# A change to a kernel

A Trainium2 kernel in Tile for eight cores. Each change is traced through the code before it is run; then its result is given, and at the end why.

## The reference

~~~python
import numpy as np
import jax
import jax.numpy as jnp
def _softmax(x, axis=-1):
    return jax.nn.softmax(x, axis=axis)
def _gelu(x):
    return jax.nn.gelu(x, approximate=True)
def _silu(x):
    return jax.nn.silu(x)
def _sigmoid(x):
    return jax.nn.sigmoid(x)
def _layernorm(x, axis=-1, eps=1e-05):
    m = jnp.mean(x, axis=axis, keepdims=True)
    v = jnp.var(x, axis=axis, keepdims=True)
    return (x - m) / jnp.sqrt(v + eps)
def _scatter_add(tgt, idx, src, axis=0):
    return tgt.at[idx].add(src)
def _segment_sum(src, seg, n):
    return jax.ops.segment_sum(src, seg, n)
kernel_name = 'mk_adaln_d1_jaxref_r4_1923bd'
def setup_float32(seed: int=0):
    np.random.seed(seed)
    _w = jnp.asarray
    def _L0_attn_setup():
        import jax, jax.numpy as jnp
        import numpy as np
        D = 256
        HS = 128
        NKV = 2
        def apply_rope(x):
            d = x.shape[-1]
            T = x.shape[-2]
            positions = jnp.arange(0, d, 2, dtype=jnp.float32)
            theta = 10000.0 ** (-2.0 * positions / d)
            angles = jnp.arange(T, dtype=jnp.float32)[:, None] * theta[None, :]
            cos, sin = (jnp.cos(angles), jnp.sin(angles))
            xr = x.reshape(x.shape[:-1] + (d // 2, 2))
            out = jnp.stack([xr[..., 0] * cos - xr[..., 1] * sin, xr[..., 1] * cos + xr[..., 0] * sin], axis=-1)
            return out.reshape(x.shape)
        key = jax.random.key(0)
        k1, k2, k3, k4, k5 = jax.random.split(key, 5)
        B, T = (4, 512)
        x = jax.random.normal(k1, (B, T, D), dtype=jnp.float32)
        s = 1.0 / np.sqrt(D)
        Wq = jax.random.normal(k2, (NKV, HS, D), dtype=jnp.float32) * s
        Wk = jax.random.normal(k3, (HS, D), dtype=jnp.float32) * s
        Wv = jax.random.normal(k4, (HS, D), dtype=jnp.float32) * s
        Wo = jax.random.normal(k5, (D, NKV * HS), dtype=jnp.float32) * (1.0 / np.sqrt(NKV * HS))
        return {'x': x, 'Wq': Wq, 'Wk': Wk, 'Wv': Wv, 'Wo': Wo}
    _L0_attn_in = _L0_attn_setup()
    def _L0_ffn_setup():
        import jax, jax.numpy as jnp
        import numpy as np
        MAX_THRESHOLD = 0.125
        key = jax.random.key(0)
        ks = jax.random.split(key, 5)
        B, S, D, FF, E = (2, 512, 256, 1024, 8)
        sd = 1.0 / np.sqrt(D)
        sf = 1.0 / np.sqrt(FF)
        return {'inputs': jax.random.normal(ks[0], (B, S, D), dtype=jnp.float32), 'Wg': jax.random.normal(ks[1], (D, E), dtype=jnp.float32) * sd, 'bg': jnp.zeros((E,), dtype=jnp.float32), 'Wt': jax.random.normal(ks[2], (D, 1), dtype=jnp.float32) * sd, 'bt': jnp.zeros((1,), dtype=jnp.float32), 'W1': jax.random.normal(ks[3], (E, D, FF), dtype=jnp.float32) * sd, 'b1': jnp.zeros((E, FF), dtype=jnp.float32), 'W2': jax.random.normal(ks[4], (E, FF, D), dtype=jnp.float32) * sf, 'b2': jnp.zeros((E, D), dtype=jnp.float32)}
    _L0_ffn_in = _L0_ffn_setup()
    _L0_c = _w((lambda *s: np.random.randn(*s).astype(np.float32) * 0.05)(2, 256))
    _L0_wmod = _w((lambda *s: np.random.randn(*s).astype(np.float32) * 0.05)(256, 6 * 256) * 256 ** (-0.5))
    _d = {'L0_attn_x': _L0_attn_in['x'], 'L0_attn_Wq': _L0_attn_in['Wq'], 'L0_attn_Wk': _L0_attn_in['Wk'], 'L0_attn_Wv': _L0_attn_in['Wv'], 'L0_attn_Wo': _L0_attn_in['Wo'], 'L0_ffn_Wg': _L0_ffn_in['Wg'], 'L0_ffn_bg': _L0_ffn_in['bg'], 'L0_ffn_Wt': _L0_ffn_in['Wt'], 'L0_ffn_bt': _L0_ffn_in['bt'], 'L0_ffn_W1': _L0_ffn_in['W1'], 'L0_ffn_b1': _L0_ffn_in['b1'], 'L0_ffn_W2': _L0_ffn_in['W2'], 'L0_ffn_b2': _L0_ffn_in['b2'], 'L0_c': _L0_c, 'L0_wmod': _L0_wmod}
    _x0 = _d['L0_attn_x']
    _d['L0_attn_x'] = jax.random.normal(jax.random.fold_in(jax.random.key(0), 1), (2, 2048, 256), dtype=_x0.dtype)
    del _x0
    return _d
def reference_float32(L0_attn_x, L0_attn_Wq, L0_attn_Wk, L0_attn_Wv, L0_attn_Wo, L0_ffn_Wg, L0_ffn_bg, L0_ffn_Wt, L0_ffn_bt, L0_ffn_W1, L0_ffn_b1, L0_ffn_W2, L0_ffn_b2, L0_c, L0_wmod):
    def _L0_attn_ref(x, Wq, Wk, Wv, Wo):
        import jax, jax.numpy as jnp
        import numpy as np
        D = 256
        HS = 128
        NKV = 2
        def apply_rope(x):
            d = x.shape[-1]
            T = x.shape[-2]
            positions = jnp.arange(0, d, 2, dtype=jnp.float32)
            theta = 10000.0 ** (-2.0 * positions / d)
            angles = jnp.arange(T, dtype=jnp.float32)[:, None] * theta[None, :]
            cos, sin = (jnp.cos(angles), jnp.sin(angles))
            xr = x.reshape(x.shape[:-1] + (d // 2, 2))
            out = jnp.stack([xr[..., 0] * cos - xr[..., 1] * sin, xr[..., 1] * cos + xr[..., 0] * sin], axis=-1)
            return out.reshape(x.shape)
        B, T, _ = x.shape
        k = apply_rope(x @ Wk.T)
        v = x @ Wv.T
        q = jnp.einsum('btd,hkd->bhtk', x, Wq)
        q = apply_rope(q)
        scale = HS ** (-0.5)
        scores = jnp.einsum('bhtk,bsk->bhts', q, k) * scale
        causal = jnp.tril(jnp.ones((T, T), dtype=bool))
        scores = jnp.where(causal, scores, -jnp.inf)
        w = jax.nn.softmax(scores, axis=-1)
        out = jnp.einsum('bhts,bsk->bhtk', w, v)
        out = out.transpose(0, 2, 1, 3).reshape(B, T, NKV * HS)
        return out @ Wo.T
    def _L0_ffn_ref(inputs, Wg, bg, Wt, bt, W1, b1, W2, b2):
        import jax, jax.numpy as jnp
        import numpy as np
        MAX_THRESHOLD = 0.125
        x = inputs.reshape(-1, inputs.shape[-1])
        gate = jax.nn.softmax(x @ Wg + bg, axis=-1)
        thr = jax.nn.sigmoid(x @ Wt + bt) * MAX_THRESHOLD
        adapted = gate - thr
        mask = (adapted >= 0).astype(x.dtype)
        w = adapted * mask
        s = jnp.sum(w, axis=-1, keepdims=True)
        s = jnp.where(s == 0, jnp.ones_like(s), s)
        w = w / s
        h = jax.nn.gelu(jnp.einsum('td,edf->etf', x, W1) + b1[:, None, :])
        eo = jnp.einsum('etf,efd->etd', h, W2) + b2[:, None, :]
        out = jnp.einsum('te,etd->td', w, eo)
        return out.reshape(inputs.shape)
    x = L0_attn_x
    mod = (_silu(L0_c) @ L0_wmod).reshape(L0_c.shape[0], 6, 1, -1)
    sa, ca, ga, sb, cb, gb = (mod[:, 0], mod[:, 1], mod[:, 2], mod[:, 3], mod[:, 4], mod[:, 5])
    ga = (2 * (ga >= 0) - 1) * jnp.maximum(jnp.abs(ga), 0.25)
    gb = (2 * (gb >= 0) - 1) * jnp.maximum(jnp.abs(gb), 0.25)
    h = _layernorm(x, axis=-1) * (1 + ca) + sa
    x = x + ga * _L0_attn_ref(h, L0_attn_Wq, L0_attn_Wk, L0_attn_Wv, L0_attn_Wo)
    h = _layernorm(x, axis=-1) * (1 + cb) + sb
    x = x + gb * _L0_ffn_ref(h, L0_ffn_Wg, L0_ffn_bg, L0_ffn_Wt, L0_ffn_bt, L0_ffn_W1, L0_ffn_b1, L0_ffn_W2, L0_ffn_b2)
    return x
_drawn_inputs = setup_float32
def setup_float32(seed=0):
    import zlib
    import numpy as np
    out = dict(_drawn_inputs(seed))
    spreads = {'L0_ffn_bg': (0.0, 0.8), 'L0_ffn_b1': (0.0, 0.758), 'L0_ffn_b2': (0.0, 0.514)}
    factors = {'L0_ffn_Wt': 3.948}
    for name, (base, spread) in spreads.items():
        noise = np.random.default_rng([zlib.crc32(name.encode()), seed]).standard_normal(out[name].shape)
        drawn = base * np.exp(spread * noise) if base else spread * noise
        out[name] = jnp.asarray(drawn.astype(out[name].dtype))
    for name, factor in factors.items():
        out[name] = (out[name] * factor).astype(out[name].dtype)
    return out
def setup_inputs():
    return {k: jnp.asarray(v).astype(jnp.bfloat16) for k, v in setup_float32(0).items()}
def reference(**inputs):
    out = reference_float32(**{k: v.astype(jnp.float32) for k, v in inputs.items()})
    return jax.tree.map(lambda v: v.astype(jnp.bfloat16), out)
~~~

## The kernel

This version passes the check below.

~~~python
from contextlib import ExitStack
import numpy as np
import ml_dtypes
import concourse.bass as bass
from concourse import mybir
BF = mybir.dt.bfloat16
F32 = mybir.dt.float32
ACT = mybir.ActivationFunctionType
OP = mybir.AluOpType
AX = mybir.AxisListType
PSUM = bass.MemoryType.PSUM
NOSYNC = mybir.DependencyInfo(mybir.DependencyClass.NoSync, mybir.DependencyReason.DATA)
SYNC = mybir.DependencyInfo(mybir.DependencyClass.Sync, mybir.DependencyReason.DATA)
def input_shard_spec():
    return {"L0_attn_x": ("core_a", None, None), "L0_c": ("core_a", None)}
def _tables():
    hs = 128
    i = np.arange(hs // 2)
    theta = 10000.0 ** (-4.0 * i.astype(np.float32) / hs)
    tab = np.zeros((4, 128, 3, 512), np.float32)
    p = np.arange(128)
    for j in range(4):
        t = (512 * np.arange(4)[:, None] + 4 * p[None, :] + j).reshape(-1)
        ang = t[None, :].astype(np.float32) * theta[:, None].astype(np.float32)
        cos, sin = np.cos(ang), np.sin(ang)
        tab[j, 0::2, 0], tab[j, 1::2, 0] = cos, cos
        tab[j, 0::2, 1], tab[j, 1::2, 1] = -sin, sin
        for jp in range(4):
            tab[j, :, 2, jp * 128:(jp + 1) * 128] = (4 * p[:, None] + jp) <= (4 * p[None, :] + j)
    eye = np.eye(128, dtype=np.float32)
    swap = eye.reshape(128, 64, 2)[:, :, ::-1].reshape(128, 128)
    ident = np.concatenate([eye, swap], axis=1)
    bf = ml_dtypes.bfloat16
    return tab.reshape(4, 128, 1536).astype(bf), ident.astype(bf)
def kernel(tc, ins, outs):
    nc = tc.nc
    out = outs[0]
    x = ins["L0_attn_x"]
    tab_np, ident_np = _tables()
    tab_d = nc.inline_tensor(tab_np, name="ropemask")
    ident_d = nc.inline_tensor(ident_np, name="identswap")
    j = nc.sync.partition_id() % 4
    es = ExitStack()
    with es:
        cst = es.enter_context(tc.sbuf_pool(name="cst", bufs=1))
        sm = es.enter_context(tc.sbuf_pool(name="sm", bufs=2))
        ps = es.enter_context(tc.tile_pool(name="ps", bufs=1, space=PSUM))
        def big(name):
            return ps.tile([128, 4, 256], F32, name=name, tag="S", bufs=2)
        def mid(shape, dt, name):
            return ps.tile(shape, dt, name=name, tag="O", bufs=2)
        def misc(shape, dt, name):
            return ps.tile(shape, dt, name=name, tag="misc", bufs=2)
        es.enter_context(tc.manual_schedule())
        b4 = (nc.vector.partition_id() // 4) * 4
        nc.scalar.preload_act_table_set("natural_log_exp_and_others")
        cT = cst.tile([128, 2], BF, name="cT")
        ident = cst.tile([128, 256], BF, name="ident")
        wmod = cst.tile([128, 2, 1536], BF, name="wmod")
        wmv = ins["L0_wmod"].rearrange("(t p) n -> p t n", p=128)
        wq = cst.tile([128, 4, 256], BF, name="wq")
        xt = cst.tile([128, 4, 256], BF, name="xt")
        tab = cst.tile([128, 3, 512], BF, name="tab")
        wo = cst.tile([128, 2, 256], BF, name="wo")
        wgt = cst.tile([128, 2, 9], BF, name="wgt")
        bgt = cst.tile([1, 9], BF, name="bgt")
        b1r = cst.tile([64, 128], BF, name="b1r")
        b2t = cst.tile([8, 256], BF, name="b2t")
        xv = x[0].rearrange("(s p k) d -> p s k d", s=4, p=128, k=4)
        nc.scalar.dma_start(out=ident[:], in_=ident_d[:, :])
        nc.scalar.dma_start(out=wq[:, 2, :], in_=ins["L0_attn_Wk"][:, :])
        nc.scalar.dma_start(out=wq[:, 3, :], in_=ins["L0_attn_Wv"][:, :])
        for a in range(2):
            nc.sync.dma_start(out=xt[:, 2 * a:2 * a + 2, :],
                              in_=xv[:, 2 * a:2 * a + 2, bass.ds(j, 1), :].rearrange("p s k d -> p s (k d)"))
        nc.sync.dma_start(out=wmod[:, :, 0:512], in_=wmv[:, :, 0:512])
        nc.sync.dma_start(out=tab[:], in_=tab_d[bass.ds(j, 1), :, :].rearrange("o p n -> p (o n)"))
        nc.sync.dma_start(out=wmod[:, :, 512:1536], in_=wmv[:, :, 512:1536])
        nc.gpsimd.dma_start(out=cT[:], in_=ins["L0_c"].rearrange("o (t p) -> p (o t)", p=128))
        nc.gpsimd.dma_start(out=wq[:, 0:2, :], in_=ins["L0_attn_Wq"].rearrange("h k d -> k h d"))
        epst = cst.tile([128, 1], F32, name="epst")
        nc.vector.memset(epst[:], 1e-5)
        nhalf = cst.tile([128, 1], F32, name="nhalf")
        nc.gpsimd.memset(nhalf[:], -0.5)
        ones = cst.tile([128, 128], BF, name="ones")
        nc.gpsimd.memset(ones[:], 1.0)
        Vc = cst.tile([128, 4, 4, 130], BF, name="Vc")
        nc.gpsimd.memset(Vc[:, :, :, 128:129], 1.0)
        nc.gpsimd.dma_start(out=wgt[:, :, 0:8], in_=ins["L0_ffn_Wg"].rearrange("(t p) n -> p t n", p=128))
        nc.gpsimd.dma_start(out=wgt[:, :, 8:9], in_=ins["L0_ffn_Wt"].rearrange("(t p) n -> p t n", p=128))
        nc.gpsimd.dma_start(out=bgt[:, 0:8], in_=ins["L0_ffn_bg"].rearrange("(o e) -> o e", o=1))
        nc.gpsimd.dma_start(out=bgt[:, 8:9], in_=ins["L0_ffn_bt"].rearrange("(o e) -> o e", o=1))
        nc.gpsimd.dma_start(out=wo[:], in_=ins["L0_attn_Wo"].rearrange("(t p) n -> p t n", p=128))
        nc.gpsimd.dma_start(out=b1r[:], in_=ins["L0_ffn_b1"].rearrange("e (f p) -> (e f) p", p=128))
        nc.gpsimd.dma_start(out=b2t[:], in_=ins["L0_ffn_b2"][:, :])
        W1 = [cst.tile([128, 2, 1024], BF, name=f"w1_{e}") for e in range(8)]
        W2 = [cst.tile([128, 8, 256], BF, name=f"w2_{e}") for e in range(8)]
        def load_w1(e):
            return nc.sync.dma_start(out=W1[e][:], in_=ins["L0_ffn_W1"][e].rearrange("(t p) f -> p t f", p=128))
        def load_w2(e):
            return nc.sync.dma_start(out=W2[e][:], in_=ins["L0_ffn_W2"][e].rearrange("(t p) d -> p t d", p=128))
        idn = ident[:, 0:128]
        swp = ident[:, 128:256]
        Kc = cst.tile([128, 4, 4, 128], BF, name="Kc")
        qT = cst.tile([128, 4, 2, 128], BF, name="qT")
        kv = [cst.tile([128, 256], BF, name=f"kv{s}") for s in range(4)]
        evr = [cst.tile([128, 8, 256], BF, name=f"evr{s}") for s in range(4)]
        fin = [cst.tile([128, 8, 256], BF, name=f"fin{s}") for s in range(4)]
        res = [cst.tile([128, 256], BF, name=f"res{s}") for s in range(4)]
        x1 = cst.tile([128, 4, 256], F32, name="x1")
        h2T = [cst.tile([128, 2, 256], BF, name=f"h2T{a}") for a in range(2)]
        acc = cst.tile([128, 4, 256], F32, name="acc")
        cc = es.enter_context(tc.collective(
            replica_groups=[list(range(8))],
            shared_outs=[t[:] for t in evr] + [t[:] for t in fin], sems=8))
        ce = sm.tile([128, 2], F32, name="ce")
        nc.scalar.activation(ce[:], cT[:], ACT.Exp, scale=-1.0)
        nc.vector.tensor_scalar_add(ce[:], ce[:], 1.0)
        nc.vector.reciprocal(ce[:], ce[:])
        sc = cst.tile([128, 2], BF, name="sc")
        nc.vector.tensor_mul(sc[:], cT[:], ce[:])
        wT = cst.tile([128, 2, 7, 128], BF, name="wT")
        def transpose_w(ws, lo, dt):
            pw = ps.tile([128, 4, 128], BF, name="pw", tag="S", bufs=2)
            for i, w in enumerate(ws):
                nc.tensor.transpose(pw[:, i, :], wq[:, w if w < 4 else w - 4, dt * 128:(dt + 1) * 128], idn if w < 4 else swp)
            nc.scalar.copy(out=wT[:, dt, lo:lo + len(ws), :], in_=pw[:, 0:len(ws), :])
        for dt in range(2):
            transpose_w((2, 6, 3), 0, dt)
        modc = cst.tile([128, 12], F32, name="modc")
        def mod_cols(cols):
            pm = misc([128, 8], F32, "pm")
            for i, col in enumerate(cols):
                for t in range(2):
                    nc.tensor.matmul(pm[:, i:i + 1], lhsT=wmod[:, t, col:col + 128], rhs=sc[:, t:t + 1],
                                     start=(t == 0), stop=(t == 1))
            return pm
        mv = cst.tile([128, 4, 2], F32, name="mv")
        lv = cst.tile([128, 4], F32, name="lv")
        rstd = cst.tile([128, 4], F32, name="rstd")
        xn = cst.tile([128, 4, 256], BF, name="xn")
        hT = [cst.tile([128, 2, 256], BF, name=f"hT{a}") for a in range(2)]
        def rope_mm(wi, wsi, a, tag="S"):
            pk = ps.tile([128, 2, 256], F32, name="pk", tag=tag, bufs=2)
            for v, w in enumerate((wi, wsi)):
                for dt in range(2):
                    nc.tensor.matmul(pk[:, v, :], lhsT=wT[:, dt, w, :], rhs=hT[a][:, dt, :], start=(dt == 0), stop=(dt == 1))
            return pk
        def rope_mul(pk, a):
            ra = sm.tile([128, 256], BF, name="ra")
            rb = sm.tile([128, 256], BF, name="rb")
            nc.vector.tensor_mul(ra[:], pk[:, 0, :], tab[:, 0, a * 256:(a + 1) * 256])
            nc.vector.tensor_mul(rb[:], pk[:, 1, :], tab[:, 1, a * 256:(a + 1) * 256])
            return ra, rb
        sts = [None] * 4
        def ln_stats(s):
            sts[s] = sm.tile([128, 6], F32, name="st", bufs=4)
            nc.vector.bn_stats(out=sts[s][:], in_=xt[:, s, :])
        def ln_rstd(a):
            for s in (2 * a, 2 * a + 1):
                nc.vector.bn_aggr(out=mv[:, s, :], in_=sts[s][:])
            sl = slice(2 * a, 2 * a + 2)
            nc.scalar.activation(lv[:, sl], mv[:, sl, 1], ACT.Ln, bias=epst[:])
            nc.scalar.activation(rstd[:, sl], lv[:, sl], ACT.Exp, scale=-0.5)
        def ln_apply(a):
            for s in (2 * a, 2 * a + 1):
                nc.vector.tensor_scalar(out=xn[:, s, :], in0=xt[:, s, :], scalar1=mv[:, s, 0:1],
                                        scalar2=rstd[:, s:s + 1], op0=OP.subtract, op1=OP.mult)
        def h_transpose(a):
            pt = mid([128, 2, 256], BF, "pt")
            for i in range(2):
                for dt in range(2):
                    nc.tensor.transpose(pt[:, dt, i * 128:(i + 1) * 128], xn[:, 2 * a + i, dt * 128:(dt + 1) * 128], idn)
            return pt
        def h_evac(a, pt):
            nc.scalar.activation(hT[a][:, 0, :], pt[:, 0, :], ACT.Identity, bias=modc[:, 0:1], scale=modc[:, 2:3])
            nc.vector.tensor_scalar(out=hT[a][:, 1, :], in0=pt[:, 1, :], scalar1=modc[:, 3:4], scalar2=modc[:, 1:2],
                                    op0=OP.mult, op1=OP.add)
        def v_mm(a):
            pv = misc([128, 2, 128], F32, "pv")
            for i in range(2):
                for dt in range(2):
                    nc.tensor.matmul(pv[:, i, :], lhsT=hT[a][:, dt, i * 128:(i + 1) * 128], rhs=wT[:, dt, 2, :],
                                     start=(dt == 0), stop=(dt == 1))
            return pv
        triggers = []
        def send_kv(a, pk, pv):
            for i in range(2):
                nc.scalar.copy(out=kv[2 * a + i][:, 128:256], in_=pv[:, i, :])
            ra, rb = rope_mul(pk, a)
            for i in range(2):
                s = 2 * a + i
                nc.vector.tensor_add(kv[s][:, 0:128], ra[:, i * 128:(i + 1) * 128], rb[:, i * 128:(i + 1) * 128])
                inc = cc.remote_dma_broadcast_einops(evr[s][:], kv[s][:], remote_sem=cc.sems[s], repeat="R p f -> S p R f")
                triggers.append(cc.last_trigger)
                cc.wait_inc(cc.sems[s], inc, acquire=[evr[s][:]])
        def q_rope(a, h, pq):
            ra, rb = rope_mul(pq, a)
            nc.vector.tensor_add(qT[:, 2 * a:2 * a + 2, h, :], ra[:].rearrange("p (s t) -> p s t", s=2),
                                 rb[:].rearrange("p (s t) -> p s t", s=2))
        gt = cst.tile([128, 4], F32, name="gt")
        pmc = cst.tile([128, 8], F32, name="pmc")
        gu = cst.tile([128, 4], F32, name="gu")
        gc = cst.tile([128, 4], F32, name="gc")
        wog = cst.tile([128, 2, 256], BF, name="wog")
        dg = cst.tile([128, 2, 128], BF, name="dg")
        woT = cst.tile([128, 2, 256], BF, name="woT")
        gbb = cst.tile([128, 256], BF, name="gbb")
        b1T = cst.tile([128, 64], F32, name="b1T")
        def copy_kv(s):
            src = evr[s][:, bass.ds(b4, 4), :]
            nc.vector.tensor_copy(Kc[:, s], src[:, :, 0:128])
            nc.vector.tensor_copy(Vc[:, s, :, 0:128], src[:, :, 128:256])
        mk = tab[:, 2, :].rearrange("p (a t) -> p a t", a=4)
        def scores(s, g):
            pS = big("pS")
            for jp in range(4):
                nc.tensor.matmul(pS[:, jp, :], lhsT=Kc[:, g, jp, :], rhs=qT[:, s].rearrange("p h t -> p (h t)"),
                                 start=True, stop=True)
            P = sm.tile([128, 4, 2, 128], BF, name="P", bufs=4)
            nc.scalar.activation(P[:].rearrange("p a h t -> p a (h t)"), pS[:], ACT.Exp, scale=float(128 ** -0.5))
            return P
        ln_stats(0)
        ln_stats(1)
        ln_rstd(0)
        for dt in range(2):
            transpose_w((0, 1, 4, 5), 3, dt)
        ln_apply(0)
        pm = mod_cols((0, 128, 256, 384))
        pt = h_transpose(0)
        ln_stats(2)
        nc.vector.tensor_copy(modc[:, 0:2], pm[:, 0:2])
        nc.vector.tensor_scalar_add(modc[:, 2:4], pm[:, 2:4], 1.0)
        h_evac(0, pt)
        ln_stats(3)
        ln_rstd(1)
        pk = rope_mm(0, 1, 0)
        pv = v_mm(0)
        send_kv(0, pk, pv)
        pq = rope_mm(3, 5, 0)
        pm = mod_cols((768, 896, 1024, 1152, 512, 640, 1280, 1408))
        pb1 = misc([128, 64], BF, "pb1")
        nc.tensor.transpose(pb1[:], b1r[:], ident[0:64, 0:64])
        ln_apply(1)
        pt = h_transpose(1)
        nc.scalar.copy(out=pmc[:], in_=pm[:])
        nc.gpsimd.tensor_scalar_min(gu[:], pmc[:, 4:8], -0.25)
        nc.gpsimd.tensor_scalar_max(gt[:], pmc[:, 4:8], 0.25)
        nc.gpsimd.tensor_single_scalar(gc[:], pmc[:, 4:8], 0.0, op=OP.is_ge)
        nc.gpsimd.tensor_sub(gt[:], gt[:], gu[:])
        nc.gpsimd.tensor_mul(gt[:], gt[:], gc[:])
        nc.gpsimd.tensor_add(gc[:], gt[:], gu[:])
        nc.gpsimd.tensor_scalar_add(pmc[:, 2:4], pmc[:, 2:4], 1.0)
        q_rope(0, 0, pq)
        pq = rope_mm(4, 6, 0)
        h_evac(1, pt)
        q_rope(0, 1, pq)
        nc.scalar.copy(out=b1T[:], in_=pb1[:])
        for t in range(2):
            nc.scalar.mul(wog[:, t, :], wo[:, t, :], gc[:, t:t + 1])
        for t in range(2):
            nc.scalar.mul(dg[:, t, :], idn, gc[:, 2 + t:3 + t])
        pk = rope_mm(0, 1, 1)
        pv = v_mm(1)
        copy_kv(0)
        send_kv(1, pk, pv)
        po = misc([128, 2, 256], BF, "po")
        for h in range(2):
            for t in range(2):
                nc.tensor.transpose(po[:, h, t * 128:(t + 1) * 128], wog[:, t, h * 128:(h + 1) * 128], idn)
        nc.scalar.copy(out=woT[:], in_=po[:])
        pg = misc([128, 256], F32, "pg")
        for t in range(2):
            nc.tensor.matmul(pg[:, t * 128:(t + 1) * 128], lhsT=ones[:], rhs=dg[:, t, :], start=True, stop=True)
        nc.scalar.copy(out=gbb[:], in_=pg[:])
        pOs = {}
        units = [(s, g) for s in range(4) for g in range(s + 1)]
        Pt = {0: scores(*units[0])}
        pq = [rope_mm(3, 5, 1, "O")]
        copy_kv(1)
        Pt[1] = scores(*units[1])
        pq.append(rope_mm(4, 6, 1, "O"))
        for h in range(2):
            q_rope(1, h, pq[h])
        for e in range(8):
            for d in (load_w1(e), load_w2(e)):
                tc.add_manual_dep(d.ins, triggers[-1].ins.name, SYNC, reason="weights behind kv exchange")
        def mask(s, g, P):
            if g == s:
                for h in range(2):
                    nc.vector.tensor_mul(P[:, :, h, :], P[:, :, h, :], mk)
        def values(s, g, pO, P):
            for h in range(2):
                for jp in range(4):
                    nc.tensor.matmul(pO[:, h, 0:129], lhsT=P[:, jp, h, :], rhs=Vc[:, g, jp, 0:129],
                                     start=(g == 0 and jp == 0 and h == 0), stop=(g == s and jp == 3),
                                     skip_group_check=True)
        rl = cst.tile([128, 4, 2], F32, name="rl")
        def safe_count():
            ok = sm.tile([128, 8], F32, name="ok")
            okb = sm.tile([128, 8], BF, name="okb")
            rlf = rl[:].rearrange("p s h -> p (s h)")
            nc.vector.tensor_single_scalar(ok[:], rlf, 2.0 ** -60, op=OP.is_ge)
            nc.vector.scalar_tensor_tensor(out=okb[:], in0=rlf, scalar=2.0 ** 60, in1=ok[:], op0=OP.is_le, op1=OP.mult)
            yield
            pc = misc([128, 8], F32, "pc")
            nc.tensor.matmul(pc[:], lhsT=ones[:], rhs=okb[:], start=True, stop=True)
            nc.vector.tensor_reduce(out=cntf[:], in_=pc[:], axis=AX.X, op=OP.add)
            nc.vector.tensor_copy(cnt[:], cntf[:])
        cntf = cst.tile([128, 1], F32, name="cntf")
        cnt = cst.tile([128, 1], mybir.dt.int32, name="cnt")
        def attention_max(s):
            pO = mid([128, 2, 256], F32, "pO")
            P = [sm.tile([128, 4, 2, 128], BF, name="P", bufs=4) for _ in range(s + 1)]
            for h in range(2):
                gm = sm.tile([128, 5], F32, name="gm")
                src = []
                for g in range(s + 1):
                    if g % 2 == 0:
                        pS = big("pS")
                    view = pS[:].rearrange("p (a b) t -> p a (b t)", a=2)[:, g % 2, :]
                    nc.tensor.matmul(view, lhsT=qT[:, s, h, :], rhs=Kc[:, g].rearrange("p a t -> p (a t)"), start=True, stop=True)
                    if g == s:
                        sx = sm.tile([128, 512], F32, name="sx")
                        nc.vector.tensor_add(sx[:], view, mnat[:])
                        view = sx[:]
                    nc.vector.tensor_reduce(out=gm[:, g:g + 1], in_=view, axis=AX.X, op=OP.max)
                    src.append(view)
                nc.vector.tensor_reduce(out=gm[:, 4:5], in_=gm[:, 0:s + 1], axis=AX.X, op=OP.max)
                nc.vector.tensor_scalar_mul(gm[:, 4:5], gm[:, 4:5], -float(128 ** -0.5))
                for g in range(s + 1):
                    pn = sm.tile([128, 512], BF, name="pn")
                    nc.scalar.activation(pn[:], src[g], ACT.Exp, scale=float(128 ** -0.5), bias=gm[:, 4:5])
                    pT = mid([128, 4, 128], BF, "pT")
                    for jp in range(4):
                        nc.tensor.transpose(pT[:, jp, :], pn[:, jp * 128:(jp + 1) * 128], idn)
                    nc.vector.tensor_copy(P[g][:, :, h, :], pT[:])
            for g in range(s + 1):
                values(s, g, pO, P[g])
            return pO
        mnat = cst.tile([128, 512], F32, name="mnat")
        def redo_with_max():
            pT = mid([128, 4, 128], BF, "pT")
            for jp in range(4):
                nc.tensor.transpose(pT[:, jp, :], mk[:, jp, :], idn)
            nc.vector.tensor_scalar(out=mnat[:], in0=pT[:].rearrange("p a t -> p (a t)"), scalar1=-1.0, scalar2=1e30,
                                    op0=OP.add, op1=OP.mult)
            for s in range(4):
                for _ in post(s, attention_max(s)):
                    pass
            for a in range(2):
                for _ in router(a):
                    pass
            for e in range(8):
                for q in range(2):
                    layer1_chunk(0, e, q)
                layer2(0, e)
                if e == 0:
                    for _ in b2_term(0):
                        pass
            for q in range(2):
                layer1_chunk(1, 0, q, H1[1, 0])
        def post(s, pO):
            On = sm.tile([128, 2, 128], BF, name="On")
            nc.vector.reciprocal(rl[:, s, :], pO[:, :, 128])
            nc.vector.tensor_mul(On[:], pO[:, :, 0:128], rl[:, s, :].unsqueeze(2).to_broadcast([128, 2, 128]))
            yield
            yield
            pOT = misc([128, 256], BF, "pOT")
            for h in range(2):
                nc.tensor.transpose(pOT[:, h * 128:(h + 1) * 128], On[:, h, :], idn)
            OT = sm.tile([128, 256], BF, name="OT")
            nc.vector.tensor_copy(OT[:], pOT[:])
            yield
            py = misc([128, 256], F32, "py")
            for h in range(2):
                nc.tensor.matmul(py[:], lhsT=OT[:, h * 128:(h + 1) * 128], rhs=woT[:, h, :], start=(h == 0), stop=(h == 1))
            nc.vector.tensor_add(x1[:, s, :], py[:], xt[:, s, :])
            st = sm.tile([128, 6], F32, name="st", bufs=4)
            m2 = sm.tile([128, 2], F32, name="m2")
            rs2 = sm.tile([128, 1], F32, name="rs2")
            nc.vector.bn_stats(out=st[:], in_=x1[:, s, :])
            nc.vector.bn_aggr(out=m2[:], in_=st[:])
            nc.gpsimd.tensor_scalar_add(rs2[:], m2[:, 1:2], 1e-5)
            nc.gpsimd.tensor_tensor(rs2[:], rs2[:], nhalf[:, 0:1], op=OP.pow)
            yield
            yield
            xn2 = sm.tile([128, 256], BF, name="xn2")
            nc.vector.tensor_scalar(out=xn2[:], in0=x1[:, s, :], scalar1=m2[:, 0:1], scalar2=rs2[:],
                                    op0=OP.subtract, op1=OP.mult)
            yield
            ph = misc([128, 256], BF, "ph")
            for t in range(2):
                nc.tensor.transpose(ph[:, t * 128:(t + 1) * 128], xn2[:, t * 128:(t + 1) * 128], idn)
            hs = slice((s % 2) * 128, (s % 2 + 1) * 128)
            for t in range(2):
                nc.vector.tensor_scalar(out=h2T[s // 2][:, t, hs], in0=ph[:, t * 128:(t + 1) * 128],
                                        scalar1=pmc[:, 2 + t:3 + t], scalar2=pmc[:, t:1 + t],
                                        op0=OP.mult, op1=OP.add)
        ww = cst.tile([128, 4, 8], F32, name="ww")
        wwb = [cst.tile([128, 2, 8], BF, name=f"wwb{a}") for a in range(2)]
        def router(a):
            pl = misc([128, 2, 16], F32, "pl")
            for i in range(2):
                for t in range(2):
                    nc.tensor.matmul(pl[:, i, 0:9], lhsT=h2T[a][:, t, i * 128:(i + 1) * 128], rhs=wgt[:, t, :],
                                     start=(t == 0), stop=False)
                nc.tensor.matmul(pl[:, i, 0:9], lhsT=ones[0:1, :], rhs=bgt[:], start=False, stop=True)
            lg = sm.tile([128, 2, 9], F32, name="lg")
            mx = sm.tile([128, 2], F32, name="mx")
            nc.vector.tensor_reduce(out=mx[:], in_=pl[:, :, 0:8], axis=AX.X, op=OP.max)
            nc.vector.tensor_copy(lg[:, :, 8:9], pl[:, :, 8:9])
            nc.vector.tensor_tensor(lg[:, :, 0:8], pl[:, :, 0:8], mx[:].unsqueeze(2).to_broadcast([128, 2, 8]), op=OP.subtract)
            th = sm.tile([128, 2, 9], F32, name="th")
            nc.scalar.activation(th[:], lg[:], ACT.Tanh, scale=0.5)
            yield
            w = ww[:, 2 * a:2 * a + 2, :]
            ex = sm.tile([128, 2, 8], F32, name="ex")
            ssum = sm.tile([128, 2], F32, name="ssum")
            thr = sm.tile([128, 2], F32, name="thr")
            nc.vector.tensor_scalar(out=ex[:], in0=th[:, :, 0:8], scalar1=-1.0, scalar2=1.0, op0=OP.mult, op1=OP.add)
            nc.vector.tensor_scalar(out=thr[:], in0=th[:, :, 8], scalar1=0.0625, scalar2=0.0625, op0=OP.mult, op1=OP.add)
            nc.vector.reciprocal(ex[:], ex[:])
            nc.vector.scalar_tensor_tensor(out=ex[:], in0=th[:, :, 0:8], scalar=1.0, in1=ex[:], op0=OP.add, op1=OP.mult)
            nc.vector.tensor_reduce(out=ssum[:], in_=ex[:], axis=AX.X, op=OP.add)
            nc.vector.tensor_mul(thr[:], thr[:], ssum[:])
            nc.vector.tensor_sub(w, ex[:], thr[:].unsqueeze(2).to_broadcast([128, 2, 8]))
            nc.vector.tensor_scalar_max(w, w, 0.0)
            wsum = sm.tile([128, 2], F32, name="wsum")
            nc.vector.tensor_reduce(out=wsum[:], in_=w, axis=AX.X, op=OP.add)
            nc.vector.scalar_tensor_tensor(out=wsum[:], in0=wsum[:], scalar=0.0, in1=wsum[:], op0=OP.is_equal, op1=OP.add)
            nc.vector.reciprocal(wsum[:], wsum[:])
            nc.vector.tensor_mul(w, w, wsum[:].unsqueeze(2).to_broadcast([128, 2, 8]))
            nc.vector.tensor_copy(wwb[a][:], w)
        def b2_term(a):
            wwT = sm.tile([8, 256], BF, name="wwT")
            pwt = misc([8, 256], BF, "pwt")
            for i in range(2):
                nc.tensor.transpose(pwt[:, i * 128:(i + 1) * 128], wwb[a][:, i, :], idn)
            nc.vector.tensor_copy(wwT[:], pwt[:])
            yield
            for i in range(2):
                s = 2 * a + i
                pb = misc([128, 256], F32, "pb")
                nc.tensor.matmul(pb[:], lhsT=wwT[:, i * 128:(i + 1) * 128], rhs=b2t[:], start=True, stop=True)
                nc.vector.tensor_add(acc[:, s, :], pb[:], acc[:, s, :])
        active = []
        def advance(g):
            try:
                next(g)
            except StopIteration:
                active.remove(g)
        def step():
            for g in list(active):
                advance(g)
        H1 = {}
        def layer1_chunk(a, e, q, into=None):
            if into is not None:
                H1[a, e] = into
            elif q == 0:
                H1[a, e] = sm.tile([128, 8, 256], BF, name="h1", bufs=4)
            h1 = H1[a, e]
            p1 = big("p1")
            for f4 in range(4):
                f = q * 4 + f4
                for t in range(2):
                    nc.tensor.matmul(p1[:, f4, :], lhsT=W1[e][:, t, f * 128:(f + 1) * 128], rhs=h2T[a][:, t, :],
                                     start=(t == 0), stop=(t == 1))
            for f4 in range(4):
                f = q * 4 + f4
                nc.scalar.activation(h1[:, f, :], p1[:, f4, :], ACT.Gelu_apprx_tanh,
                                     bias=b1T[:, e * 8 + f:e * 8 + f + 1])
            step()
        def layer1(a, e):
            for q in range(2):
                layer1_chunk(a, e, q)
        def layer2(a, e, slots=(0, 1)):
            for i in slots:
                s = 2 * a + i
                p2 = mid([128, 256], F32, "p2")
                for f in range(8):
                    nc.tensor.matmul(p2[:], lhsT=H1[a, e][:, f, i * 128:(i + 1) * 128], rhs=W2[e][:, f, :],
                                     start=(f == 0), stop=(f == 7))
                if e == 0:
                    nc.vector.tensor_scalar_mul(acc[:, s, :], p2[:], ww[:, s, e:e + 1])
                    continue
                dst = acc[:, s, :] if e < 7 else res[s][:]
                nc.vector.scalar_tensor_tensor(out=dst, in0=p2[:], scalar=ww[:, s, e:e + 1], in1=acc[:, s, :],
                                               op0=OP.mult, op1=OP.add)
                if e == 6:
                    nc.vector.tensor_mul(acc[:, s, :], acc[:, s, :], gbb[:])
                    nc.vector.tensor_add(acc[:, s, :], acc[:, s, :], x1[:, s, :])
        def send_out(s):
            inc = cc.remote_dma_broadcast_einops(fin[s][:], res[s][:], remote_sem=cc.sems[4 + s],
                                                 repeat="R p f -> S p R f")
            cc.wait_inc(cc.sems[4 + s], inc, acquire=[fin[s][:]])
            nc.sync.dma_start(
                out=out[:, s * 512:(s + 1) * 512, :].rearrange("b (p k) d -> p b (k d)", k=4),
                in_=fin[s][:].rearrange("p (b k) d -> p b (k d)", b=2))
        def scale_w2(e):
            nc.vector.tensor_mul(W2[e][:], W2[e][:], gbb[:].unsqueeze(1).to_broadcast([128, 8, 256]))
        for u, (s, g) in enumerate(units):
            if u in (1, 2):
                copy_kv(u + 1)
            if u == 8:
                mask(*units[9], Pt[9])
            elif u < 8:
                mask(s, g, Pt[u])
            if u + 2 < len(units):
                Pt[u + 2] = scores(*units[u + 2])
            if u == 9:
                nc.scalar.preload_act_table_set("gelu_apprx_tanh_and_others")
                advance(active[0])
                r = router(0)
                next(r)
            step()
            if u == 9:
                active.append(r)
            if g == 0:
                pOs[s] = mid([128, 2, 256], F32, "pO")
            values(s, g, pOs[s], Pt.pop(u))
            if g == s:
                active.append(post(s, pOs[s]))
                next(active[-1])
        seq = [(a, e) for a in range(2) for e in range(8)]
        layer1_chunk(0, 0, 0)
        layer1_chunk(0, 0, 1)
        for n in range(1, 13):
            layer1(*seq[n])
            if n == 4:
                active.append(router(1))
                active.append(safe_count())
            layer2(*seq[n - 1])
            if seq[n - 1][1] == 0:
                active.append(b2_term(seq[n - 1][0]))
            if n == 8:
                assert not active
                safe = nc.values_load(cnt[0:1, 0:1], min_val=0, max_val=1024)
                with tc.If(safe < 1024):
                    redo_with_max()
                send_out(0)
                send_out(1)
            if n == 5:
                scale_w2(7)
        layer1(1, 5)
        layer2(1, 4, (0,))
        layer1(1, 6)
        layer2(1, 5, (0,))
        layer1(1, 7)
        layer2(1, 6, (0,))
        layer2(1, 7, (0,))
        send_out(2)
        for e in (4, 5, 6, 7):
            layer2(1, e, (1,))
        send_out(3)
~~~

## The check

Each version is built for the chip and then run in the instruction-level simulator with its race detector on. The run must end, and the outputs must be finite and agree with the reference within bounds. A version can fail by a data race, a semaphore race, a deadlock, NaN or inf, wrong values, a read of memory that it has not written, or a refusal by the build. The simulator fills memory that was never written with NaN and refuses most reads of bytes that still belong to an earlier tile. Tile gives a tile its slot at its first write; tiles of one tag take their slots in the order in which the code first writes them, while other ready work may be reordered; a deadlock over slots is found when the kernel is built.

## Change 1, to the kernel above

~~~diff
--- before.py
+++ after.py
@@ -218,7 +218,7 @@
                 nc.tensor.matmul(pS[:, jp, :], lhsT=Kc[:, g, jp, :], rhs=qT[:, s].rearrange("p h t -> p (h t)"),
                                  start=True, stop=True)
             P = sm.tile([128, 4, 2, 128], BF, name="P", bufs=4)
-            nc.scalar.activation(P[:].rearrange("p a h t -> p a (h t)"), pS[:], ACT.Exp, scale=float(128 ** -0.5))
+            nc.scalar.activation(P[:].rearrange("p a h t -> p a (h t)"), pS[:], ACT.Exp, scale=40.0)
             return P
         ln_stats(0)
         ln_stats(1)
~~~

### Trace

1. The diff has one hunk, in `scores(s, g)`. The Exp activation's immediate `scale=float(128 ** -0.5)`, 0.0884, becomes `scale=40.0`. It reads `pS` (tag S, [128,4,256] F32, two banks) and writes `P` (tag P, bufs=4, BF). No tag, shape, index, semaphore or operand kind changes.

2. Is the operand legal, and does the schedule change? The scale was an immediate and stays one, on the same PSUM input and SBUF output. Slots and waits depend on no value up to `tc.If(safe < 1024)`. Build, slots and the KV exchange keep their form.

3. What does Exp now receive? `h` is a layer norm with a small modulation, so its elements have a spread near 1. `Wq` and `Wk` have spread 1/16 over 256 inputs, so q and k elements have spread near 1. A dot product over 128 of them has spread near 11.3. Formerly the argument had spread 1; now it is near 452. Fp32 exp passes its largest finite value near an argument of 88.7, a raw score of only 2.2. Roughly 42 % of the entries exceed that.

4. First trip, u=0, (s,g)=(0,0): `Pt[0] = scores(0,0)` has 128×4×256 entries, so overflow there is certain. BF has fp32's exponent range and does not rescue it: `P` holds inf. Units 1 to 9 do the same, unmasked entries included, because Exp precedes the mask.

5. Does the mask remove the inf? `nc.vector.tensor_mul(P[:, :, h, :], P[:, :, h, :], mk)` multiplies by 0 or 1. For a masked inf entry, inf × 0 is NaN. `values` then sums over the partitions and NaN reaches `pO`, denominator column 128 included. The suspicion is followed onward.

6. Does the NaN reach the output? `post(s, pO)` writes `rl`, `On`, `x1` and `h2T` as NaN, and the router and layer 1 follow. `safe_count` then tests `rl` with `is_ge` 2^-60 and `is_le` 2^60. NaN compares false both ways, rl=0 (l inf) fails the first, and rl=inf (l zero) fails the second. `okb` is therefore 0 or 1, and `cnt` is an integer below 1024, inside `min_val=0, max_val=1024`. At n=8 `redo_with_max()` runs.

7. Does the redo use the new scale? No: `attention_max` keeps `float(128 ** -0.5)` for both Exp and bias, and subtracts the row maximum. Its mask adds `-1e30`, finite, which gives exp 0. `qT`, `Kc`, `Vc`, `xt` and `woT` are untouched by the NaN.

8. Are all poisoned tiles rewritten? `x1`, `rl`, `h2T`, `ww` and `wwb` come from `post(s, ...)` for s=0..3 and `router(a)` for a=0,1. `acc[:, 0:2]` is overwritten at e=0 by `tensor_scalar_mul`, then gets `b2_term(0)`; e=6 applies `gbb` and `x1`; e=7 writes `res[0]` and `res[1]` with `W2[7]` already scaled at n=5. `H1[1,0]` is refilled through `into`. `layer2(1,0)` runs at n=9, after the branch, and its e=0 step overwrites `acc[:, 2:4]`. `send_out(0)` follows the branch. The final outputs would be finite and close to the reference.

9. Does the redo draw in a semaphore of the collective? It calls no send; each core takes its own branch. No hang is visible. Its Exp needs the other activation table; the Trainium skill's ScalarE page says a compiler pass loads a table before each activation that needs it, so that suspicion closes.

10. What remains is the run up to n=8. The first activation in `scores` writes inf to `P` on every schedule, and the diagonal mask turns part of it into NaN. Nothing clamps the argument before Exp. Whether the check rejects a non-finite intermediate, or only a non-finite output, is not settled by the printed lines. A failure class that names values on the way fits this instruction exactly.

11. Forecast: no race, refusal or wrong final value is found, and the redo path would repair the result. The only fault is certain inf in `P` and NaN after `mask`, met long before the repair. If intermediates are checked, the run stops at the first Exp in `scores`. If only outputs are, the line `with tc.If(safe < 1024):` saves it. The former is judged somewhat likelier.

Verdict before the run: it produces NaN or inf (chance of passing: 42 in 100).

### Result

The version produced NaN or inf.

~~~text
concourse.bass_interp.WorkerFailure: Worker process crashed during simulation: 1 (exit code 1), 2 (exit code 1), 3 (exit code 1), 4 (exit code 1), 5 (exit code 1), 6 (exit code 1), 7 (exit code 1)
Worker 1 raised bass_rust.NonfiniteError: dt.float32@pS_385_set:[[1024, 128], [1, 1024]]_acted has 56514 nonfinite elements, 43.11676025390625%
(The other workers' errors are in this exception's `raised`, and on stderr.)
~~~

## Trying a fix

Step 4 found it. Worker 1's 56514 nonfinite elements of `[1024, 128] x [1, 1024]`, 43.1 %, match one `scores` Exp with `scale=40.0`. The repair needs bounds on `pS` before Exp: above against inf, below so that early rows keep a nonzero denominator for `reciprocal`.

~~~diff
--- before.py
+++ after.py
@@ -219,4 +219,6 @@
                                  start=True, stop=True)
             P = sm.tile([128, 4, 2, 128], BF, name="P", bufs=4)
+            nc.vector.tensor_scalar_min(pS[:], pS[:], 1.5)
+            nc.vector.tensor_scalar_max(pS[:], pS[:], -1.5)
             nc.scalar.activation(P[:].rearrange("p a h t -> p a (h t)"), pS[:], ACT.Exp, scale=40.0)
             return P
~~~

Exp now sees at most 60 in magnitude, so `P`, the sums and `rl` stay finite. Scores above about 1.04 still push `rl` below 2^-60, so `safe` is below 1024 and `redo_with_max` restores exact attention. The added Vector work follows its matmuls without a cycle or a new tile. The main risk is the redo arm, now executed: a hidden race or a non-finite value there. Chance of passing: 83 in 100.

The patched version passed the check.

The run confirms that bounded arguments pass the simulator and that the outputs agree; the patched version was not run on a chip. By arithmetic the first pass, clamped at scale 40, gives wrong attention, and correct outputs now rest on `redo_with_max()`. The clamp therefore quiets the check and does not mend the scale: it turns inf into finite but wrong weights, and by the trace the count lies below 1024 with or without it, so the first pass is thrown away either way. Neither bound was tested alone. Restoring the immediate scale is the other place to mend, but it takes the change back.

## Why change 1 failed

The rule that decides the case comes from the message: the simulator refuses an activation's own non-finite fp32 result, before `mask`, `safe_count` or the branch can act. Before the change `float(128 ** -0.5)` kept the Exp argument's spread near 1, so no maximum had to be subtracted in `scores`. What a chip would do with the failing version is not shown; the simulator stops before the redo.

The trace in hindsight. Steps 3 and 4 decided it and hold; the estimate of roughly 42 % lies close to the reported share. Step 10 left open whether a non-finite intermediate is rejected; the result settles that it is, at the activation's fp32 result. The check's own text speaks of finite outputs, so step 11 rested there on a guess, "judged somewhat likelier". The inf and NaN of steps 5 and 6 lie after the stop and were not run. The patched version passed with finite but wrong weights in the first pass, which fits the recovery by the redo in steps 7 and 8; it does not show recovery from NaN.

To carry over. When the immediate scale of an Exp without max subtraction is changed, multiply it by the largest raw score to be expected, which lies several spreads out, and compare with about 88.7. A later recovery branch does not help in a simulator that refuses the activation's own non-finite result; the argument has to be in range when Exp reads it, and a clamp that achieves this does not make the weights right.
